# A change to a kernel

A Trainium2 kernel in Tile. Each change is traced through the code before it is run; then its result is given, and at the end why.

## The inputs

The reference program's inputs, by name, type and shape:

~~~text
L0_attn_x: float32 [1, 4096, 256]
L0_attn_Wq: float32 [256, 256]
L0_attn_bq: float32 [256]
L0_attn_Wk: float32 [256, 256]
L0_attn_bk: float32 [256]
L0_attn_Wv: float32 [256, 256]
L0_attn_bv: float32 [256]
L0_attn_Wo: float32 [256, 256]
L0_attn_bo: float32 [256]
L0_attn_dp_w1: float32 [256, 128]
L0_attn_dp_b1: float32 [128]
L0_attn_ln_g: float32 [128]
L0_attn_ln_b: float32 [128]
L0_attn_dp_w2: float32 [128, 1]
L0_attn_dp_b2: float32 [1]
L0_attn_g_w1: float32 [1, 16]
L0_attn_g_b1: float32 [16]
L0_attn_g_w2: float32 [16, 1]
L0_attn_g_b2: float32 [1]
L0_ffn_w_shared_in: float32 [256, 512]
L0_ffn_w_shared_out: float32 [256, 256]
L0_ffn_w1_shared: float32 [256, 512]
L0_ffn_w2: float32 [8, 256, 256]
L0_ffn_w_gate: float32 [256, 8]
L0_ffn_gate_bias: float32 [8]
L0_c: float32 [1, 256]
L0_wmod: float32 [256, 1536]
L1_attn_Wq: float32 [256, 256]
L1_attn_Wk: float32 [256, 256]
L1_attn_Wv: float32 [256, 256]
L1_attn_Wb: float32 [256, 4]
L1_attn_Wgamma: float32 [256, 4]
L1_attn_rot_logit: float32 [4]
L1_attn_conv_q: float32 [256, 4]
L1_attn_conv_k: float32 [256, 4]
L1_attn_conv_v: float32 [256, 4]
L1_attn_o_norm_w: float32 [64]
L1_attn_Wo: float32 [256, 256]
L1_attn_frac_conv_w: float32 [4, 256, 2]
L1_attn_frac_gate_w: float32 [256, 1]
L1_attn_frac_gate_b: float32 [1]
L1_attn_mixer_norm_w: float32 [256]
L1_ffn_weight_q: int8 [256, 256]
L1_ffn_weight_scale: float32 [256]
L1_ffn_bias: float32 [256]
L1_c: float32 [1, 256]
L1_wmod: float32 [256, 1536]
~~~

## The kernel

This version passes the check below. Parts that the changes do not touch are left out, as marked.

~~~python
from contextlib import ExitStack
import concourse.bass as bass
import concourse.tile as tile
from concourse import mybir
from concourse._compat import with_exitstack
F32 = mybir.dt.float32
F32R = mybir.dt.float32r
BF16 = mybir.dt.bfloat16
I8 = mybir.dt.int8
I32 = mybir.dt.int32
AF = mybir.ActivationFunctionType
ALU = mybir.AluOpType
AX = mybir.AxisListType
PSUM = bass.MemoryType.PSUM
P = 128
S = 4096
C = 256
NT = S // P
NB = S // 512
MASKED = -1e30
LN_EPS = 1e-5
V_N = 16 * 17 + 15
AHEAD = 4
HIGH = -4096
ROUND = 12582912.0
K_ID = 0
K_ONE = K_ID + P
K_RANK = K_ONE + 1
K_N = K_RANK + 8
C_QK = 0
C_KQ = C_QK + P
C_N = C_KQ + P
D_INC = 0
D_CH = D_INC + P
D_EYE = D_CH + 4
D_N = D_EYE + 16 * 32
LEAD = 26
RATE = 14 / 15
KEPT = 9
def _constants():
# ... lines 41 to 60 left out
    trig = np.concatenate([np.cos(ang), np.sin(ang)], axis=1).astype(f)
    return {"const_k": k, "const_causal": causal, "const_delta": delta, "const_trig": trig}
def _straightest(low, high):
    path, n = [float(low[0])], len(low) - 1
    while len(path) <= n:
        x, y = len(path) - 1, path[-1]
        least, most, at_least, at_most = -1e9, 1e9, n, n
        for z in range(x + 1, n + 1):
            a, b = (low[z] - y) / (z - x), (high[z] - y) / (z - x)
            if a > most:
                at, slope = at_most, most
                break
            if b < least:
                at, slope = at_least, least
                break
            if a >= least:
                least, at_least = a, z
            if b <= most:
                most, at_most = b, z
        else:
            at, slope = at_least, max(least, 0.0)
        path += [y + slope * (w - x) for w in range(x + 1, at + 1)]
    return path
class _Net:
    def __init__(self, ctx, tc, a, out):
        self.ctx, self.tc, self.nc, self.a, self.out = ctx, tc, tc.nc, a, out
        self.n = 0
    def t(self, pool, shape, tag, dt=F32, bufs=None):
        self.n += 1
        more = {} if bufs is None else {"bufs": bufs}
        return pool.tile(shape, dt, tag=tag, name=f"{tag}_{self.n}", **more)
    def rows(self, pool, vec, n, tag):
        t = self.t(pool, [P, n], tag)
        self.nc.sync.dma_start(out=t, in_=vec.partition_broadcast(P))
        return t
    def cols(self, pool, vec, n, tag):
        t = self.t(pool, [P, n], tag)
        self.nc.sync.dma_start(out=t, in_=vec.rearrange("(k p) -> p k", p=P))
        return t
    def weight(self, pool, w, n, tag):
        t = self.t(pool, [P, 2, n], tag)
        self.nc.sync.dma_start(out=t, in_=w.rearrange("(k p) n -> p k n", p=P))
        return t
    def power(self, pool, src, n, tag):
        r = self.t(pool, [P, n], tag)
        self.nc.gpsimd.tensor_tensor(r, src, self.mhalf[:, 0:n], ALU.pow)
        return r
    def normed(self, pool, x, tag):
        nc = self.nc
# ... lines 110 to 121 left out
    def transposed(self, psum, tag, src, outs, scale, bias):
        nc = self.nc
        for k in range(2):
            ps = self.t(psum, [P, 512], tag)
            for s in range(4):
                nc.tensor.transpose(
                    ps[:, s * P : (s + 1) * P], src[:, s, k * P : (k + 1) * P], self.ident
                )
            nc.scalar.activation(
                outs[k], ps, AF.Identity, bias=bias[:, k : k + 1], scale=scale[:, k : k + 1]
            )
    def mm(self, out, lhsT, rhs, start=True, skip=False):
        self.tc.keep_in_program_order(
            self.nc.tensor.matmul(out, lhsT, rhs, start=start, stop=True, skip_group_check=skip)
        )
    def setup(self):
        nc, a = self.nc, self.a
        self.const = cp = self.ctx.enter_context(self.tc.tile_pool(name="const", bufs=1))
        self.k = self.t(cp, [P, K_N], "k")
        nc.sync.dma_start(out=self.k, in_=a["const_k"])
        self.ident = self.k[:, K_ID : K_ID + P]
        self.identb = self.t(cp, [P, P], "identb", BF16)
        nc.vector.tensor_copy(self.identb, self.ident)
        self.mhalf = self.t(cp, [P, 8], "mhalf")
        nc.vector.memset(self.mhalf, -0.5)
        with self.tc.tile_pool(name="modw", bufs=2) as wp, self.tc.tile_pool(
# ... lines 148 to 150 left out
    def modulation(self, layer, wp, pp):
# ... lines 152 to 161 left out
        ps = self.t(pp, [P, 8], "pc")
        for n, part in enumerate((0, 1, 3, 4)):
            for ch in range(2):
                for k in range(2):
# ... lines 166 to 177 left out
        for part, name in ((2, "ga"), (5, "gb"), (3, "sbr"), (4, "cbr")):
            if layer == 0 and part in (3, 4):
                continue
            pr = self.t(pp, [P, C], "pr")
# ... lines 182 to 188 left out
            elif name == "cbr":
                nc.vector.tensor_scalar(row, pr, 1.0, None, ALU.add)
            else:
                g = self.t(wp, [P, C], "g")
                nc.vector.tensor_copy(g, pr)
# ... lines 194 to 200 left out
            m[name] = row
        return m
    def attention(self):
        nc, tc, a = self.nc, self.tc, self.a
        ap_ = self.ctx_attn
        self.vall = self.t(ap_, [P, NT, V_N], "vall")
        self.kts = [[self.t(ap_, [P, S], f"kt{i}{p}", F32R) for p in range(2)] for i in range(2)]
        for pair in self.kts:
            for kt in pair:
                nc.gpsimd.memset(kt.bitcast(F32), 1.0)
        nc.gpsimd.memset(self.vall, 1.0)
        dp = self.ctx.enter_context(tc.tile_pool(name="halves", bufs=1, space=bass.MemoryType.DRAM))
        self.kd = self.t(dp, [3 * C, S], "kd")
        self.qd = self.t(dp, [3 * C, S], "qd")
        causal = self.t(ap_, [P, C_N], "causal", BF16)
        nc.gpsimd.dma_start(out=causal, in_=a["const_causal"])
        self.masks = []
        for at in (C_QK, C_KQ):
            four = self.t(ap_, [P, 4, P], f"mask{at}", BF16)
            nc.vector.tensor_copy(four, causal[:, at : at + P].unsqueeze(1).to_broadcast([P, 4, P]))
            self.masks.append(four)
        self.mxs = [self.t(ap_, [P, 4, 4, 2 + NB], f"mx{i}") for i in range(2)]
        for m in self.mxs:
            nc.gpsimd.memset(m, MASKED)
        steps = [(0, T) for T in range(4)]
        for g in range(3):
            steps += [(g, 7), (g + 1, 0), (g, 6), (g + 1, 1), (g, 5), (g, 4), (g + 1, 2), (g + 1, 3)]
        self.steps = steps + [(3, T) for T in (7, 6, 5, 4)]
        with ExitStack() as c:
            e = c.enter_context
            self.qp = e(tc.tile_pool(name="q", bufs=AHEAD))
            self.rowp = e(tc.tile_pool(name="rowp", bufs=2))
            self.ps_m = e(tc.tile_pool(name="ps_m", bufs=2, space=PSUM))
            self.order_maxima()
            self.attn_inputs()
            self.pexp = e(tc.tile_pool(name="pexp", bufs=10))
            self.small = e(tc.tile_pool(name="asmall", bufs=2))
            self.ps_e = e(tc.tile_pool(name="ps_e", bufs=3, space=PSUM))
            self.ps_o = e(tc.tile_pool(name="ps_o", bufs=1, space=PSUM))
            self.interleave()
    def order_maxima(self):
        steps = self.steps
        self.halves_of = [2 * (4 * T + 3) for _, T in steps]
        order = []
        for k, n in enumerate(self.halves_of):
            order += [(k, False)] * 3 + ([(k - 1, True)] if k else []) + [(k, False)] * (n - 3)
        order.append((len(steps) - 1, True))
        self.order = order
        self.need = [order.index((k, True)) + 1 for k in range(len(steps))]
        self.first = [order.index((k, False)) for k in range(len(steps))] + [len(order)]
        self.streams, self.q, self.done = {}, {}, 0
    def ahead(self, upto):
        while self.done < upto:
            k, _ = self.order[self.done]
            if k not in self.streams:
                self.streams[k] = iter(self.maxima(*self.steps[k], k))
            next(self.streams[k])()
            self.done += 1
    def interleave(self):
        steps, need, first, order, ahead = self.steps, self.need, self.first, self.order, self.ahead
        start = [sum(self.halves_of[:k]) for k in range(len(steps) + 1)]
        last = {g: max(i for i, step in enumerate(steps) if step[0] == g) for g, _ in steps}
        low, high = [self.done] * (start[-1] + 1), [len(order)] * (start[-1] + 1)
        for k in range(len(steps)):
            for at in range(max(start[k] - 4, 0), len(low)):
                low[at] = max(low[at], need[k])
            for at in range(start[k], start[k + 1] + 1):
                loaded = k + AHEAD - (k > 0 and at < start[k] + 4)
                high[at] = min(high[at], first[min(loaded, len(steps))])
        pace = _straightest(low, [max(h, l) for h, l in zip(high, low)])
        self.load_keys(1)
        values, tail = None, None
        for i, (g, T) in enumerate(steps):
            if i and i + AHEAD - 1 < len(steps):
                self.load_queries(*steps[i + AHEAD - 1])
            for of, at in last.items():
                if at == i - 1 and of + 2 < 4:
                    self.load_keys(of + 2)
            ahead(need[i])
            for n, (logits, made) in enumerate(self.weighted(g, T)):
                for half in range(2):
                    logits[half]()
                    ahead(round(pace[start[i] + 2 * n + half + 1]))
                    if half and tail is not None:
                        tail()
                        tail = None
                    if values is not None:
                        tail = values(half) or tail
                values = made
        values(0)
        values(1)()
    def load_keys(self, g, b=None):
        cols = slice(0, S) if b is None else slice(512 * b, 512 * (b + 1))
        for h in range(4):
            pair, par = divmod(h, 2)
            r = 48 * (4 * g + h)
            self.nc.sync.dma_start(
                out=self.kts[g % 2][pair][64 * par : 64 * par + 48, cols].bitcast(F32),
                in_=self.kd[r : r + 48, cols],
            )
    def load_queries(self, g, T):
        cols = slice(512 * T, 512 * (T + 1))
        qs = [self.t(self.qp, [P, 512], f"q{pair}", F32R) for pair in range(2)]
        for h in range(4):
            pair, par = divmod(h, 2)
            r = 48 * (4 * g + h)
            self.nc.sync.dma_start(
                out=qs[pair][64 * par : 64 * par + 48, :].bitcast(F32), in_=self.qd[r : r + 48, cols]
            )
        self.q[g, T] = qs
    def attn_inputs(self):
        nc, tc, a = self.nc, self.tc, self.a
        m = self.mods[0]
        gate = self.t(self.ctx_attn, [P, NT], "gate")
        with tc.tile_pool(name="aw", bufs=1) as wp, tc.tile_pool(name="ain", bufs=2) as ip, tc.tile_pool(
            name="aps", bufs=4, space=PSUM
        ) as pp:
# ... lines 318 to 343 left out
            for b in range(NB):
                x4 = self.t(ip, [P, 4, C], "x4")
                nc.sync.dma_start(out=x4, in_=xs[:, 4 * b : 4 * b + 4, :])
                self.normed(ip, x4, "a")
                cols = slice(512 * b, 512 * (b + 1))
                hT = self.t(ip, [P, 2, 512], "hT")
                self.transposed(pp, "ps", x4, [hT[:, k, :] for k in range(2)], m["ca"], m["sa"])
# ... lines 351 to 369 left out
                for s2 in range(2):
# ... lines 371 to 377 left out
                    for s in range(2):
                        nc.vector.tensor_tensor(
                            self.values(4 * b + 2 * s2 + s),
                            ps[:, s, :].rearrange("p (h d) -> p h d", d=16),
                            bv.rearrange("p (h d) -> p h d", d=16),
# ... lines 383 to 398 left out
                pd = self.t(pp, [16, 512], "ps")
                nc.tensor.matmul(pd, w2b, gel, start=True, stop=True)
                g16 = self.t(ip, [16, 512], "g16", bufs=1)
                nc.scalar.activation(g16, pd, AF.Gelu, bias=gbias, scale=gw1)
                pg = self.t(pp, [P, 4], "ps")
                for s in range(4):
                    nc.tensor.matmul(
                        pg[:, s : s + 1], g16[:, s * P : (s + 1) * P], gw2, start=True, stop=True
                    )
                nc.vector.tensor_copy(glog[:, 4 * b : 4 * b + 4], pg)
                if 1 <= b <= AHEAD:
                    self.load_queries(*self.steps[b - 1])
                self.ahead(min(self.first[min(b, AHEAD)], self.first[AHEAD] * b // (NB - 1)))
            nc.scalar.activation(gate, glog, AF.Tanh, bias=gb2)
            for n in range(NT):
                v = self.values(n)
                nc.gpsimd.tensor_scalar(v, v, gate[:, n : n + 1], 1.0, ALU.mult, ALU.mult)
    def values(self, n):
        return self.vall[:, n, 0 : 16 * 17].rearrange("p (h d) -> p h d", d=17)[:, :, 0:16]
    def maxima(self, g, T, k):
        nc = self.nc
        kts, qs = self.kts[g % 2], self.q[g, T]
        mx = self.mxs[k % 2]
        pieces = []
        def add(pair, tiles, reduced, masked=False):
            ps = []
            def piece():
                ps.append(self.t(self.ps_m, [P, 2, 512], "m"))
                if masked:
                    for par in range(2):
                        self.mm(
                            ps[0][:, par, :], self.identb, self.masks[0].rearrange("p s k -> p (s k)"), skip=True
                        )
                for s, at, lo, w in tiles:
                    for par in range(2):
                        rows = slice(64 * par, 64 * par + 48)
                        self.mm(
                            ps[0][:, par, at : at + w],
                            qs[pair][rows, s * P : (s + 1) * P],
                            kts[pair][rows, lo : lo + w],
                            start=not masked,
                            skip=masked,
                        )
                reduced(ps[0])
            pieces.append(piece)
        def largest(pair, s, at, w, col):
            def reduced(ps):
                nc.vector.tensor_reduce(
                    mx[:, 2 * pair : 2 * pair + 2, s, col], ps[:, :, at : at + w], AX.X, ALU.max
                )
            return reduced
        def diagonal(pair):
            def reduced(ps):
                nc.vector.tensor_reduce(
                    mx[:, 2 * pair : 2 * pair + 2, :, 0],
                    ps.rearrange("p h (s k) -> p h s k", k=P),
                    AX.X,
                    ALU.max,
                )
            return reduced
        for pair in range(2):
            add(pair, [(s, P * s, 512 * T + P * s, P) for s in range(4)], diagonal(pair), masked=True)
            def both(ps, pair=pair):
                largest(pair, 1, 0, P, 1)(ps)
                largest(pair, 3, P, 3 * P, 1)(ps)
# ... lines 464 to 469 left out
        def halves():
            nm = self.t(self.rowp, [P, 4, 4], "nm")
            nc.vector.tensor_reduce(nm, mx[:, :, :, 0 : 2 + T], AX.X, ALU.max, negate=True)
            hi = pad[:, :, :, 0].rearrange("p s h -> p h s")
            nc.vector.tensor_scalar(hi.bitcast(I32), nm.bitcast(I32), HIGH, None, ALU.bitwise_and)
            nc.vector.tensor_tensor(pad[:, :, :, 1].rearrange("p s h -> p h s"), nm, hi, ALU.subtract)
        last = pieces[-1]
        pieces[-1] = lambda: (last(), halves())
        def queries():
            ps = self.t(self.ps_m, [P, 2, 512], "m")
            for s in range(4):
                self.mm(ps[0:8, 0, s * P : (s + 1) * P], pad[:, s].rearrange("p h z -> p (h z)"), self.ident)
            rows = self.t(self.rowp, [8, 512], "mrow")
            nc.scalar.copy(rows, ps[0:8, 0, :])
            for h in range(4):
                pair, par = divmod(h, 2)
                nc.sync.dma_start(
                    out=qs[pair][64 * par + 48 : 64 * par + 50, :].bitcast(F32), in_=rows[2 * h : 2 * h + 2, :]
                )
        pieces.append(queries)
        return pieces
    def weighted(self, g, T):
        nc = self.nc
        kts, qs = self.kts[g % 2], self.q.pop((g, T))
        po = self.t(self.ps_o, [P, 512], "o")
        units = [((j, 0, 512),) for j in range(4 * T)]
        units.append(tuple((4 * T + r, P * r, P) for r in range(4)))
        units.append(((4 * T, P, 384), (4 * T + 2, 384, P)))
        units.append(((4 * T + 1, 256, 256),))
        def times_values(n, es, half):
            parts, at = [], 0
            for j, lo, w in units[n]:
                parts.append((j, lo, w, at))
                at += w
            if len(parts) == 1:
                j, lo, w, at = parts[0]
                parts = [(j, lo, w // 2, at), (j, lo + w // 2, w // 2, at + w // 2)]
            some = parts[: len(parts) // 2] if half == 0 else parts[len(parts) // 2 :]
            for i, (j, lo, w, at) in enumerate(some):
                for h in range(4):
                    head = 17 * (4 * g + h)
                    self.mm(
                        po[32 * h : 32 * h + 32, lo : lo + w],
                        self.vall[:, j, head : head + 32],
                        es[h][:, at : at + w],
                        start=(n == 0 and i == 0 and half == 0),
                        skip=True,
                    )
            if half == 0 or n + 1 < len(units):
                return None
            ot = self.t(self.small, [P, 512], "ot")
            nc.scalar.copy(ot, po)
            return lambda: self.divided(g, T, ot)
        def logits(n, es, pair):
            masked = n == 4 * T
            pss = [self.t(self.ps_e, [P, 512], "e") for _ in range(2)]
            if masked:
                for ps in pss:
                    self.mm(ps, self.identb, self.masks[1].rearrange("p s k -> p (s k)"), skip=True)
            at = 0
            for j, lo, w in units[n]:
                for par, ps in enumerate(pss):
                    rows = slice(64 * par, 64 * par + 50)
                    self.mm(
                        ps[:, at : at + w],
                        kts[pair][rows, j * P : (j + 1) * P],
                        qs[pair][rows, lo : lo + w],
                        start=not masked,
                        skip=masked,
                    )
                at += w
            for ps in pss:
                e = self.t(self.pexp, [P, 512], "e")
                nc.scalar.activation(e[:, 0:at], ps[:, 0:at], AF.Exp)
                es.append(e)
        for n in range(len(units)):
            es = []
            yield (
                [lambda n=n, es=es, pair=pair: logits(n, es, pair) for pair in range(2)],
                lambda half, n=n, es=es: times_values(n, es, half),
            )
    def divided(self, g, T, ot):
        nc = self.nc
        ps = self.t(self.ps_m, [P, 2, 512], "m")
        pt = ps[:, 0, :].rearrange("p (s h d) -> p s h d", h=4, d=32)
        for s in range(4):
            self.tc.keep_in_program_order(
                nc.tensor.transpose(pt[:, s].rearrange("p h d -> p (h d)"), ot[:, s * P : (s + 1) * P], self.ident)
            )
        rec = self.t(self.small, [P, 4, 4], "rec")
        nc.vector.reciprocal(rec, pt[:, :, :, 16])
        nc.vector.tensor_tensor(
            self.o[:, 4 * T : 4 * T + 4, 64 * g : 64 * (g + 1)].rearrange("p s (h d) -> p s h d", d=16),
            pt[:, :, :, 0:16],
            rec.unsqueeze(3).to_broadcast([P, 4, 4, 16]),
            ALU.mult,
        )
    def mixture(self):
        nc, tc = self.nc, self.tc
        with ExitStack() as c:
            e = c.enter_context
            self.mw = e(tc.tile_pool(name="mw", bufs=1))
            self.ms = e(tc.tile_pool(name="ms", bufs=2))
            self.pa = e(tc.tile_pool(name="mpa", bufs=4, space=PSUM))
            self.pb = e(tc.tile_pool(name="mpb", bufs=4, space=PSUM))
# ... lines 575 to 577 left out
            for b in range(NB):
                ahead = self.before_experts(b + 1) if b + 1 < NB else []
                slots = [0, 0, 1, 2, 3, 5, 7, 7, 9, 10, 10, 11, 12, 13, 14, 15, 16, 17]
                for n, f in enumerate(self.experts(b)):
                    f()
                    while ahead and slots[-len(ahead)] <= n:
                        ahead.pop(0)()
    def halves(self, full, high, low, ordered=True):
        nc = self.nc
        cut = self.t(self.ms, [P, 512], "cut")
        ins = nc.vector.tensor_scalar(cut.bitcast(I32), full.bitcast(I32), HIGH, None, ALU.bitwise_and)
        if ordered:
            self.dv(ins)
        nc.scalar.copy(high, cut)
        nc.gpsimd.tensor_tensor(low, full, cut, ALU.subtract)
    def mixture_weights(self):
# ... lines 594 to 597 left out
        def load(b):
            nc.sync.dma_start(out=self.x[:, 4 * b : 4 * b + 4, :], in_=xs[:, 4 * b : 4 * b + 4, :])
# ... lines 600 to 610 left out
        for name, tag in (("L0_ffn_w_shared_in", "wsi"), ("L0_ffn_w1_shared", "w1s")):
# ... lines 612 to 614 left out
            for k in range(2):
                self.halves(full[:, k], t[:, 0, k], t[:, 1, k], ordered=False)
            w["in"].append(t)
        w["so"] = self.weight(wp, a["L0_ffn_w_shared_out"], C, "wso")
        nc.gpsimd.tensor_tensor(
# ... lines 620 to 623 left out
        for k in range(2):
            for e in range(0, 8, 2):
                es = slice(e, e + 2)
                full = self.t(self.ms, [P, 2, C], "w2f")
                nc.sync.dma_start(
                    out=full,
                    in_=a["L0_ffn_w2"][es, k * P : (k + 1) * P, :].rearrange("e p c -> p e c"),
                )
                nc.vector.tensor_tensor(full, full, gb2, ALU.mult)
                parts = (full, w["2"][:, 0, k, es], w["2"][:, 1, k, es])
                self.halves(*(t.rearrange("p e c -> p (e c)") for t in parts), ordered=False)
        for b in range(1, NB):
            load(b)
    def before_experts(self, b):
# ... lines 638 to 644 left out
        wd = self.t(sp, [P, 4, 8], "wd")
        self.hidden = (hid0, hid1, wd) if b == 0 else self.hidden
        self.following = (hid0, hid1, wd)
        st = self.t(sp, [P, 4, 6], "st")
# ... lines 649 to 652 left out
        def biased(b):
            if b < NB:
                x4 = self.x[:, 4 * b : 4 * b + 4, :]
                nc.gpsimd.tensor_tensor(x4, x4, w["bo"].unsqueeze(1).to_broadcast([P, 4, C]), ALU.add)
        def attended(k):
            ps = self.t(self.pa, [P, 512], "a")
            for s in range(4):
                self.tp(ps[:, s * P : (s + 1) * P], self.o[:, 4 * b + s, k * P : (k + 1) * P], self.ident)
            nc.scalar.copy(oT[:, k, :], ps)
            if k == 0 and b == 0:
                biased(0)
        def projected(half):
            ps = self.t(self.pa, [P, 2, C], "a")
            for s2 in range(2):
                s = 2 * half + s2
                for k in range(2):
                    self.mma(ps[:, s2, :], oT[:, k, s * P : (s + 1) * P], w["o"][:, k, :], k, 2)
            xh = x4[:, 2 * half : 2 * half + 2, :]
            self.dv(nc.vector.tensor_tensor(xh, ps, xh, ALU.add))
            for s in (2 * half, 2 * half + 1):
                self.dv(nc.vector.bn_stats(st[:, s, :], x4[:, s, :]))
        def statistics():
            for s in range(4):
                self.dv(nc.vector.bn_aggr(mv[:, s, :], st[:, s, :]))
            ve = self.t(sp, [P, 4], "ve")
            self.dv(nc.vector.tensor_scalar(ve, mv[:, :, 1], LN_EPS, None, ALU.add))
            nc.gpsimd.tensor_tensor(rs, ve, self.mhalf[:, 0:4], ALU.pow)
            biased(b + 1)
        def applied():
            self.dv(nc.vector.scalar_tensor_tensor(nm, mv[:, :, 0], -1.0, rs, ALU.mult, ALU.mult))
            for s in range(4):
                nc.scalar.activation(
                    xn[:, s, :], x4[:, s, :], AF.Identity, bias=nm[:, s : s + 1], scale=rs[:, s : s + 1]
                )
        def by_channel(k):
            ps = self.t(self.pa, [P, 512], "a")
            for s in range(4):
                self.tp(ps[:, s * P : (s + 1) * P], xn[:, s, k * P : (k + 1) * P], self.ident)
            nc.scalar.activation(
                hT[:, k, :], ps, AF.Identity, bias=m["sb"][:, k : k + 1], scale=m["cb"][:, k : k + 1]
            )
            self.halves(hT[:, k], hs[:, 0, k], hs[:, 1, k])
        def wide(t):
            return t.unsqueeze(2).to_broadcast([P, 4, 8])
        def gate():
            pg = self.t(self.pa, [P, 4, 8], "a")
# ... lines 699 to 708 left out
            ex = self.t(sp, [P, 4, 8], "ex")
            nc.scalar.activation(ex, lg, AF.Exp)
            self.ex = ex
        def chosen():
# ... lines 713 to 720 left out
            for n in range(2):
# ... lines 722 to 725 left out
                self.dv(nc.vector.tensor_tensor(one, one, rank, ALU.mult))
                first = self.t(sp, [P, 4], f"first{n}")
                self.dv(nc.vector.tensor_reduce(first, one, AX.X, ALU.max))
                self.dv(nc.vector.tensor_tensor(one, one, wide(first), ALU.is_equal))
                if n == 0:
                    left = self.t(sp, [P, 4, 8], "left")
                    self.dv(nc.vector.scalar_tensor_tensor(left, one, -2.0, pr, ALU.mult, ALU.add))
                    picked = one
                else:
                    self.dv(nc.vector.tensor_tensor(picked, picked, one, ALU.add))
            self.dv(nc.vector.tensor_tensor(wd, pr, picked, ALU.mult))
        sums = {}
        def hidden(i, hc, second):
            sums[second] = ps = self.t(self.pa, [P, 512], "a")
            cols = slice(second * C + hc * P, second * C + (hc + 1) * P)
            products = [(k, wi, hi) for k in range(2) for wi, hi in ((0, 0), (0, 1), (1, 0))]
            for n, (k, wi, hi) in enumerate(products):
                self.mma(ps, w["in"][i][:, wi, k, cols], hs[:, hi, k, :], n, len(products))
            if not second:
                return
            sl = self.t(sp, [P, 512], "sl")
            nc.scalar.activation(sl, sums[0], AF.Silu)
            if i == 0:
                self.dv(nc.vector.tensor_tensor(hid0[:, hc, :], ps, sl, ALU.mult))
                return
            self.dv(nc.vector.tensor_tensor(sl, ps, sl, ALU.mult))
            self.halves(sl, hid1[:, 0, hc], hid1[:, 1, hc])
# ... lines 753 to 774 left out
        def shared(x, rows):
            ps = self.t(self.pb, [P, C], "b")
            for k in range(2):
                self.mma(ps, hid0[:, k, rows], w["so"][:, k, :], k, 2)
            self.dv(nc.vector.tensor_tensor(x, ps, x, ALU.add))
# ... lines 780 to 801 left out
    def layer1(self):
        nc, tc, a = self.nc, self.tc, self.a
        with ExitStack() as c:
            e = c.enter_context
            self.wp = wp = e(tc.tile_pool(name="lw", bufs=1))
            self.sp = e(tc.tile_pool(name="ls", bufs=2))
            self.kept = e(tc.tile_pool(name="lk", bufs=KEPT))
            self.dp = e(tc.tile_pool(name="ld", bufs=2, space=bass.MemoryType.DRAM))
            self.pf = e(tc.tile_pool(name="lf", bufs=4, space=PSUM))
            self.pw = e(tc.tile_pool(name="lpw", bufs=1, space=PSUM))
# ... lines 812 to 823 left out
            def alone(b):
                while self.solved < b + 1:
                    next(front, None)
                    self.solving()
# ... lines 828 to 831 left out
            for at in back:
# ... lines 833 to 835 left out
                while ahead >= 1.0:
                    next(front, None)
                    ahead -= 1.0
    def stream(self, parts):
        waiting = []
        def later(n, f, quiet=False):
            waiting.append([n, f, quiet])
        def due(step):
            for w in waiting:
                w[0] -= step
            while any(w[0] <= 0 for w in waiting):
                w = next(w for w in waiting if w[0] <= 0)
                waiting.remove(w)
                w[1]()
                if not w[2]:
                    yield None
        for at in parts(later):
            yield at
            yield from due(1)
        while waiting:
            yield from due(1)
    def layer1_weights(self):
# ... lines 858 to 865 left out
        for src, lo, hi in (("Wb", 0, 4), ("Wgamma", 4, 8), ("frac_gate_w", 8, 9)):
# ... lines 867 to 907 left out
        for half in range(2):
# ... lines 909 to 956 left out
        def statistics(ss):
            for s in ss:
                self.dv(nc.vector.bn_stats(st[:, s, :], x4[:, s, :]))
            for s in ss:
                self.dv(nc.vector.bn_aggr(mv[:, s, :], st[:, s, :]))
        def roots():
            ve = self.t(sp, [P, 4], "nve")
            self.dv(nc.vector.tensor_scalar(ve, mv[:, :, 1], LN_EPS, None, ALU.add))
            nc.gpsimd.tensor_tensor(rs, ve, self.mhalf[:, 0:4], ALU.pow)
        def apply():
            self.dv(nc.vector.scalar_tensor_tensor(nm, mv[:, :, 0], -1.0, rs, ALU.mult, ALU.mult))
            self.xn = xn = self.t(sp, [P, 4, C], "nxn", bufs=1)
            for s in range(4):
                nc.scalar.activation(
                    xn[:, s, :], x4[:, s, :], AF.Identity, bias=nm[:, s : s + 1], scale=rs[:, s : s + 1]
                )
        return [lambda: statistics((0, 1)), lambda: statistics((2, 3)), roots, apply]
    def tp(self, out, src, ident):
        self.tc.keep_in_program_order(self.nc.tensor.transpose(out, src, ident))
    def dv(self, ins):
        self.tc.keep_in_program_order(ins)
    def mma(self, out, lhsT, rhs, k, n):
        self.tc.keep_in_program_order(
            self.nc.tensor.matmul(out, lhsT, rhs, start=(k == 0), stop=(k == n - 1))
        )
# ... lines 982 to 1024 left out
        for par in range(2):
# ... lines 1026 to 1058 left out
        by = [self.t(sp, [P, 8, 32, 2], f"by{z}", bufs=1) for z in range(2)]
# ... lines 1060 to 1075 left out
        def turned():
            t = self.t(sp, [P, 8, 64], "turned", bufs=1)
            self.dv(
                nc.vector.tensor_tensor(t[:, :, 0:32], by[0][:, :, :, 0], by[1][:, :, :, 1], ALU.subtract)
            )
            self.dv(nc.vector.tensor_tensor(t[:, :, 32:64], by[1][:, :, :, 0], by[0][:, :, :, 1], ALU.add))
            self.dv(nc.vector.tensor_tensor(rot8, rot8, t, ALU.add))
            kept["sq"] = t
            nc.scalar.activation(t, rot8, AF.Square)
# ... lines 1085 to 1131 left out
        def mixed():
            self.dv(nc.vector.scalar_tensor_tensor(mixer, mixer, rg, w["gmw"], ALU.mult, ALU.mult))
            x = self.x[:, 4 * b + s, :]
            nc.gpsimd.tensor_tensor(x, mixer, x, ALU.add)
# ... lines 1136 to 1142 left out
        ps = [self.t(self.pf, [P, 2, 2, P], "f") for _ in range(2)]
# ... lines 1144 to 1156 left out
    def products(self, n, later):
# ... lines 1158 to 1161 left out
        ps = [self.t(self.pf, [P, 2, P], "f") for _ in range(2)]
        for pair in range(2):
# ... lines 1164 to 1166 left out
        L = self.t(sp, [P, 4, P], "L", bufs=1)
        for par in range(2):
# ... lines 1169 to 1178 left out
    def solve(self, b, later):
        nc, sp, w, Ls = self.nc, self.sp, self.w, self.Ls
        T = self.t(sp, [P, 16, 32], "T", bufs=1)
        nc.scalar.copy(T.rearrange("p m r -> p (m r)"), w["masks"][:, D_EYE:])
        def column(j):
# ... lines 1184 to 1194 left out
            self.dv(nc.vector.tensor_tensor(below, below, step[:, 0:m, 0:n], ALU.subtract))
        def last():
            column(30)
            dU = self.t(self.dp, [4, 4, 4, 32, 32], "dU")
# ... lines 1199 to 1210 left out
        def begin():
            self.columns = [lambda j=j: column(j) for j in range(30)] + [last]
        later(8, begin, quiet=True)
    def solving(self, n=2):
        for f in self.columns[:n]:
            f()
        self.columns = self.columns[n:]
# ... lines 1218 to 1238 left out
    def from_inverse(self, n):
        nc, kept = self.nc, self.tiles[n]
        U = self.U[n % 6]
        ps = self.t(self.pf, [P, 4, P], "f")
# ... lines 1243 to 1303 left out
        ps = [self.t(self.pf, [P, 2, P], "f") for _ in range(2)]
        for pair in range(2):
# ... lines 1306 to 1311 left out
        for par, ps in enumerate(ps):
# ... lines 1313 to 1317 left out
        po = self.t(self.pw, [P, 2, 512], "o")
# ... lines 1319 to 1358 left out
    def normed_outputs(self, n):
        nc, kept = self.nc, self.tiles[n]
        o = kept["o"]
        self.dv(
            nc.vector.tensor_tensor(
                o.rearrange("p (a b) d -> p b a d", b=2),
                kept.pop("po")[:, :, 0:128].rearrange("p b (a d) -> p b a d", d=64),
                kept.pop("ro").rearrange("p (a b) -> p b a", b=2).unsqueeze(3).to_broadcast([P, 2, 2, 64]),
                ALU.mult,
            )
        )
    def outputs_by_channel(self, n):
        nc, kept = self.nc, self.tiles[n]
        ps = self.t(self.pf, [P, 2, P], "f")
        for k in range(2):
            self.tp(ps[:, k, :], kept["o"][:, 2 * k : 2 * k + 2, :].rearrange("p h d -> p (h d)"), self.ident)
        oT = self.t(self.sp, [P, 2, P], "oT")
        nc.scalar.copy(oT, ps)
        kept["oT"] = oT
    def projected(self, n):
        kept = self.tiles[n]
        kept["px"] = ps = self.t(self.pf, [P, C], "f")
        for k in range(2):
            self.mma(ps, kept["oT"][:, k, :], self.w["o"][:, k, :], k, 2)
    def added(self, n):
        nc, sp, kept = self.nc, self.sp, self.tiles[n]
        x = self.x[:, n, :]
        self.dv(nc.vector.tensor_tensor(x, kept.pop("px"), x, ALU.add))
        st = self.t(sp, [P, 6], "yst")
        kept["mv"] = mv = self.t(sp, [P, 2], "ymv")
        self.dv(nc.vector.bn_stats(st, x))
        self.dv(nc.vector.bn_aggr(mv, st))
        ve = self.t(sp, [P, 1], "yve")
        nc.gpsimd.tensor_scalar(ve, mv[:, 1:2], LN_EPS, None, ALU.add)
        kept["rs"] = self.power(sp, ve, 1, "yrs")
    def moved(self, n):
        nc, sp, kept, m = self.nc, self.sp, self.tiles[n], self.mods[1]
        x = self.x[:, n, :]
        kept["y"] = y = self.t(sp, [P, C], "y", bufs=1)
        mean = kept.pop("mv")[:, 0:1]
        self.dv(nc.vector.scalar_tensor_tensor(y, x, mean, m["cbr"], ALU.subtract, ALU.mult))
        self.dv(nc.vector.scalar_tensor_tensor(y, y, kept.pop("rs"), m["sbr"], ALU.mult, ALU.add))
        nc.gpsimd.tensor_tensor(x, x, self.w["bgo"], ALU.add)
        am = self.t(sp, [P, 1], "am")
        self.dv(nc.vector.tensor_reduce(am, y, AX.X, ALU.max, apply_absolute_value=True))
        kept["xs"] = xs = self.t(sp, [P, 1], "xs", bufs=3)
        self.dv(nc.vector.tensor_scalar(xs, am, 1e-6, 1.0 / 127.0, ALU.max, ALU.mult))
    def rounded(self, n):
        nc, sp, kept = self.nc, self.sp, self.tiles[n]
        y = kept.pop("y")
        rq = self.t(sp, [P, 1], "rq")
        self.dv(nc.vector.reciprocal(rq, kept["xs"]))
        self.dv(nc.vector.tensor_scalar(y, y, rq, -128.0, ALU.mult, ALU.max))
        self.dv(nc.vector.tensor_scalar(y, y, 127.0, ROUND, ALU.min, ALU.add))
        kept["xq"] = xq = self.t(sp, [P, C], "xq", BF16)
        self.dv(nc.vector.tensor_scalar(xq, y, ROUND, None, ALU.subtract))
    def rounded_by_channel(self, n):
        nc, kept = self.nc, self.tiles[n]
        ps = self.t(self.pf, [P, 2, P], "f", BF16)
        for k in range(2):
            self.tp(ps[:, k, :], kept["xq"][:, k * P : (k + 1) * P], self.identb)
        kept["xT"] = xT = self.t(self.sp, [P, 2, P], "xT", BF16)
        nc.scalar.copy(xT, ps)
    def multiplied(self, n):
        kept = self.tiles[n]
        kept["pz"] = ps = self.t(self.pf, [P, C], "f")
        for k in range(2):
            self.mma(ps, kept["xT"][:, k, :], self.w["qT"][:, k, :], k, 2)
    def stored(self, n):
        nc, kept = self.nc, self.tiles.pop(n)
        x = self.x[:, n, :]
        z = self.t(self.sp, [P, C], "z", bufs=1)
        self.dv(
            nc.vector.scalar_tensor_tensor(z, kept["pz"], kept["xs"], self.w["wsg"], ALU.mult, ALU.mult)
        )
        nc.gpsimd.tensor_tensor(x, x, z, ALU.add)
        nc.sync.dma_start(out=self.out.rearrange("o (n p) c -> n p (o c)", p=P)[n], in_=x)
@with_exitstack
def two_layers(ctx: ExitStack, tc: tile.TileContext, a: dict, out: bass.AP):
    net = _Net(ctx, tc, a, out)
    net.setup()
    with tc.tile_pool(name="heads", bufs=1) as hp:
        net.o = net.t(hp, [P, NT, C], "o")
        with tc.tile_pool(name="attn", bufs=1) as ap_:
            net.ctx_attn = ap_
            net.attention()
        xp = ctx.enter_context(tc.tile_pool(name="x", bufs=1, side="right"))
        net.x = net.t(xp, [P, NT, C], "x")
        net.mixture()
    net.layer1()
_OUTS = [((1, S, C), "float32")]
def kernel(**inputs):
# ... lines 1451 to 1456 left out
    for name, v in given.items():
# ... lines 1458 to 1461 left out
        args[name] = nc.dram_tensor(
# ... lines 1463 to 1465 left out
    out = nc.dram_tensor("out_0_dram", shape, mybir.dt.from_np(_np.dtype(dtype)), kind="ExternalOutput").ap()
# ... lines 1467 to 1471 left out
~~~

## The check

Each version is built for the chip and then run in the instruction-level simulator with its race detector on. The run must end, and the outputs must be finite and agree with the reference within bounds. A version can fail by a data race, a semaphore race, a deadlock, NaN or inf, wrong values, a read of memory that it has not written, or a refusal by the build. The simulator fills memory that was never written with NaN and refuses most reads of bytes that still belong to an earlier tile. Tile gives a tile its slot at its first write; tiles of one tag take their slots in the order in which the code first writes them, while other ready work may be reordered; a deadlock over slots is found when the kernel is built.

## Change 1, to the kernel above

~~~diff
--- before.py
+++ after.py
@@ -233,7 +233,7 @@
             self.ps_m = e(tc.tile_pool(name="ps_m", bufs=2, space=PSUM))
             self.order_maxima()
             self.attn_inputs()
-            self.pexp = e(tc.tile_pool(name="pexp", bufs=10))
+            self.pexp = e(tc.tile_pool(name="pexp", bufs=13))
             self.small = e(tc.tile_pool(name="asmall", bufs=2))
             self.ps_e = e(tc.tile_pool(name="ps_e", bufs=3, space=PSUM))
             self.ps_o = e(tc.tile_pool(name="ps_o", bufs=1, space=PSUM))
@@ -248,7 +248,7 @@
         self.order = order
         self.need = [order.index((k, True)) + 1 for k in range(len(steps))]
         self.first = [order.index((k, False)) for k in range(len(steps))] + [len(order)]
-        self.streams, self.q, self.done = {}, {}, 0
+        self.streams, self.q, self.done, self.strip = {}, {}, 0, 1
     def ahead(self, upto):
         while self.done < upto:
             k, _ = self.order[self.done]
@@ -269,7 +269,8 @@
                 high[at] = min(high[at], first[min(loaded, len(steps))])
         pace = _straightest(low, [max(h, l) for h, l in zip(high, low)])
         self.load_keys(1)
-        values, tail = None, None
+        ready, coming, credit, tails, made = [], [], 0.0, [], 0
+        self.strip = 1
         for i, (g, T) in enumerate(steps):
             if i and i + AHEAD - 1 < len(steps):
                 self.load_queries(*steps[i + AHEAD - 1])
@@ -277,18 +278,50 @@
                 if at == i - 1 and of + 2 < 4:
                     self.load_keys(of + 2)
             ahead(need[i])
-            for n, (logits, made) in enumerate(self.weighted(g, T)):
-                for half in range(2):
-                    logits[half]()
-                    ahead(round(pace[start[i] + 2 * n + half + 1]))
-                    if half and tail is not None:
-                        tail()
-                        tail = None
-                    if values is not None:
-                        tail = values(half) or tail
-                values = made
-        values(0)
-        values(1)()
+            for n, (logits, values) in enumerate(self.weighted(g, T)):
+                for h in range(4):
+                    logits(h)
+                    credit += len(values) / 4
+                    made += 1
+                    if h == 3:
+                        coming += values
+                    if made % 3:
+                        continue
+                    ahead(round(pace[start[i] + 2 * n + (h + 1) // 2]))
+                    for _ in range(len(tails)):
+                        tails.pop(0)()
+                    some = ready[: int(credit)]
+                    credit -= len(some)
+                    tails += self.times_values(some)
+                    ready = ready[len(some) :] + coming
+                    coming = []
+        for f in tails + self.times_values(ready + coming):
+            f()
+    def times_values(self, some):
+        tails = []
+        while some:
+            step, j, lo, at, es, first, last = some.pop(0)
+            g, T = step
+            w = P
+            if first:
+                self.po = self.t(self.ps_o, [P, 512], "o")
+            po = self.po
+            while not last and some and some[0][0] is step and some[0][1:4] == (j, lo + w, at + w):
+                w, last = w + P, some.pop(0)[6]
+            for h in range(4):
+                head = 17 * (4 * g + h)
+                self.mm(
+                    po[32 * h : 32 * h + 32, lo : lo + w],
+                    self.vall[:, j, head : head + 32],
+                    es[h][:, at : at + w],
+                    start=first,
+                    skip=True,
+                )
+            if last:
+                ot = self.t(self.small, [P, 512], "ot")
+                self.nc.scalar.copy(ot, po)
+                tails.append(lambda g=g, T=T, ot=ot: self.divided(g, T, ot))
+        return tails
     def load_keys(self, g, b=None):
         cols = slice(0, S) if b is None else slice(512 * b, 512 * (b + 1))
         for h in range(4):
@@ -429,8 +462,9 @@
                         self.mm(
                             ps[0][:, par, :], self.identb, self.masks[0].rearrange("p s k -> p (s k)"), skip=True
                         )
+                strips = (1 - self.strip, self.strip)
                 for s, at, lo, w in tiles:
-                    for par in range(2):
+                    for par in strips:
                         rows = slice(64 * par, 64 * par + 48)
                         self.mm(
                             ps[0][:, par, at : at + w],
@@ -491,63 +525,48 @@
     def weighted(self, g, T):
         nc = self.nc
         kts, qs = self.kts[g % 2], self.q.pop((g, T))
-        po = self.t(self.ps_o, [P, 512], "o")
+        step = (g, T)
         units = [((j, 0, 512),) for j in range(4 * T)]
         units.append(tuple((4 * T + r, P * r, P) for r in range(4)))
         units.append(((4 * T, P, 384), (4 * T + 2, 384, P)))
         units.append(((4 * T + 1, 256, 256),))
-        def times_values(n, es, half):
-            parts, at = [], 0
-            for j, lo, w in units[n]:
-                parts.append((j, lo, w, at))
-                at += w
-            if len(parts) == 1:
-                j, lo, w, at = parts[0]
-                parts = [(j, lo, w // 2, at), (j, lo + w // 2, w // 2, at + w // 2)]
-            some = parts[: len(parts) // 2] if half == 0 else parts[len(parts) // 2 :]
-            for i, (j, lo, w, at) in enumerate(some):
-                for h in range(4):
-                    head = 17 * (4 * g + h)
-                    self.mm(
-                        po[32 * h : 32 * h + 32, lo : lo + w],
-                        self.vall[:, j, head : head + 32],
-                        es[h][:, at : at + w],
-                        start=(n == 0 and i == 0 and half == 0),
-                        skip=True,
-                    )
-            if half == 0 or n + 1 < len(units):
-                return None
-            ot = self.t(self.small, [P, 512], "ot")
-            nc.scalar.copy(ot, po)
-            return lambda: self.divided(g, T, ot)
-        def logits(n, es, pair):
+        pss = {}
+        def logits(n, es, h):
             masked = n == 4 * T
-            pss = [self.t(self.ps_e, [P, 512], "e") for _ in range(2)]
-            if masked:
-                for ps in pss:
-                    self.mm(ps, self.identb, self.masks[1].rearrange("p s k -> p (s k)"), skip=True)
+            if h % 2 == 0 or not masked:
+                for h2 in (h, h + 1)[: 1 + masked]:
+                    pss[h2] = self.t(self.ps_e, [P, 512], "e")
+                    if masked:
+                        self.mm(
+                            pss[h2], self.identb, self.masks[1].rearrange("p s k -> p (s k)"), skip=True
+                        )
+            pair, par = divmod(h, 2)
+            rows = slice(64 * par, 64 * par + 50)
+            ps = pss.pop(h)
             at = 0
             for j, lo, w in units[n]:
-                for par, ps in enumerate(pss):
-                    rows = slice(64 * par, 64 * par + 50)
-                    self.mm(
-                        ps[:, at : at + w],
-                        kts[pair][rows, j * P : (j + 1) * P],
-                        qs[pair][rows, lo : lo + w],
-                        start=not masked,
-                        skip=masked,
-                    )
+                self.mm(
+                    ps[:, at : at + w],
+                    kts[pair][rows, j * P : (j + 1) * P],
+                    qs[pair][rows, lo : lo + w],
+                    start=not masked,
+                    skip=masked,
+                )
                 at += w
-            for ps in pss:
-                e = self.t(self.pexp, [P, 512], "e")
-                nc.scalar.activation(e[:, 0:at], ps[:, 0:at], AF.Exp)
-                es.append(e)
-        for n in range(len(units)):
-            es = []
-            yield (
-                [lambda n=n, es=es, pair=pair: logits(n, es, pair) for pair in range(2)],
-                lambda half, n=n, es=es: times_values(n, es, half),
-            )
+            self.strip = par
+            e = self.t(self.pexp, [P, 512], "e")
+            nc.scalar.activation(e[:, 0:at], ps[:, 0:at], AF.Exp)
+            es.append(e)
+        for n, unit in enumerate(units):
+            es, values, at = [], [], 0
+            for j, lo, w in unit:
+                for q in range(0, w, P):
+                    first = n == 0 and at == 0
+                    values.append((step, j, lo + q, at, es, first, False))
+                    at += P
+            if n + 1 == len(units):
+                values[-1] = (*values[-1][:6], True)
+            yield lambda h, n=n, es=es: logits(n, es, h), values
     def divided(self, g, T, ot):
         nc = self.nc
         ps = self.t(self.ps_m, [P, 2, 512], "m")
~~~

### Trace

1. The diff, hunk by hunk.
 - `pexp` goes from 10 to 13 slots of [P, 512] F32, 2 KiB each per partition.
 - `order_maxima` adds `self.strip = 1`.
 - `interleave` replaces the lag of one unit by lists `ready`, `coming`, `tails` and numbers `credit`, `made`. Value products are issued at every third head.
 - A new method `times_values(some)` writes `self.po` (tag "o", 1 bank), reads `vall` and `es`, and copies to `ot`.
 - `maxima` orders its two row halves by `self.strip`.
 - `weighted` now makes one head per `logits(h)` call, from tag "e" of `ps_e` (3 banks), and yields 128-column blocks.

2. Space. `pexp` grows by 6 KiB. The large printed tiles are `kts` 65536, `vall` 32*287*4 = 36736, `o` 32768, `q` 4*2*2048 = 16384 and `pexp` 26624. They come to 178048 bytes; `ot`, the row tiles, the masks, the maxima and the layer rows add about 20 KB. The Trainium skill's SBUF page gives about 208 KiB usable, so roughly 14 KB is left. PSUM holds `ps_m` 2*2 banks, `ps_e` 3 and `ps_o` 1, which is 8. Both close.

3. `strips` in `maxima`. With strip 1 it is (0, 1), with strip 0 it is (1, 0). Both halves are written either way, each `par` in its own bank of the tile. The masks precede them in program order. Closed.

4. `logits` heads. Unmasked, each h allocates `(h, h + 1)[:1]`, so one tile, popped at once. Masked, h = 0 allocates tiles for 0 and 1 and masks both, h = 1 allocates nothing and pops 1, and h = 2 and 3 do the same. Each tile is written before its `Exp`. At most two tiles wait without an `Exp`, and three banks hold them. Closed.

5. Pace indices. `start[i] + 2 * n + (h + 1) // 2` runs from `start[i]` to `start[i] + 2 * len(units)` = `start[i + 1]`, inside `pace`. At step i the limit is at most `first[i + 4]`, and `load_queries(*steps[i + 3])` has been issued at the top of step i, so `self.q` holds what `maxima` asks for. Keys of a group are reloaded at i = 10 for group 2, after all logits of step 9 were issued and before step 13's maxima start. Closed.

6. Block merging. A block is `(step, j, lo, at, es, first, last)`, and `some[0][1:4]` is (j, lo, at). A new unit begins at `at` = 0, while `at + w` is never 0, so blocks of two units never merge. For the full unit the four blocks merge to w = 512 with the start flag of the first. For the unit `((4T, P, 384), (4T+2, 384, P))` three merge and the fourth has another j. Closed.

7. Intended lifetime of `es`. Does a unit get consumed before 13 more exponentials are made? If every ready unit is taken once, unit k, complete at head 4k, is consumed by head 4k + 5 at the latest, and its first tile is 4k - 3. Nine tiles would be live, under 13. That rests on `ready` being advanced, so those lines come next:
```
some = ready[: int(credit)]
credit -= len(some)
tails += self.times_values(some)
ready = ready[len(some) :] + coming
```
`some` is a fresh list, but it is passed by reference, and `times_values` opens with `while some:` and `some.pop(0)`. On return `some` is empty, so `len(some)` in the fourth line is 0. `ready` keeps all its blocks. `credit` was reduced before the call, with the true length.

8. First trips by hand, step 0 = (0, 0), units of 4, 4 and 2 blocks.
 - made = 3: `ready` is empty, credit 3.
 - made = 4: `coming` gets unit 0's 4 blocks.
 - made = 6: nothing is taken, credit 6, `ready` = 4 blocks.
 - made = 8: `coming` gets unit 1.
 - made = 9: credit 8.5; `some` = unit 0's 4 blocks; credit 4.5. The products read e1 to e4. `ready[0:] + coming` = 8 blocks, unit 0 still at the front.
 - made = 12: credit 6; `some` = unit 0's 4 blocks again and 2 of unit 1. The first block has `first` True, so a new `po` is begun and the earlier sum is dropped uncopied.
 - made = 15: step 1's first unit has 4 blocks, so credit is 3; `some` = three blocks of unit 0 again.
 Every later event starts from the same front of the list, and the final `self.times_values(ready + coming)` reads unit 0 once more, then everything else.

9. What does this do to the slots? Tile's release of a tile depends on all its accessors. e1 to e4 are read at 9, 12, 15 and so on up to the last call. The fourteenth tile of tag "e" in `pexp` needs the slot of one of the earlier 13. e1 to e4 have readers up to the end, and e5 to e13 also have readers in the final call, because no block ever leaves `ready`. None of the 13 can be released before the closing products.

10. Can those closing products run first? `self.mm` keeps matmuls in program order, so they stand behind all logits matmuls. Head 14's logits can fill a `ps_e` bank, but its `Exp` must write e14, which has no slot. Three banks of `ps_e` then fill with heads 14, 15 and 16, and head 17's logits wait for a bank. The closing products stand behind them. The cycle is: slot of e1, final matmul on e1, head 17's logits, bank of head 14, `Exp` into e14, slot of e1. Even the 15th-head products cannot help, since later readers remain. Freedom to reorder other work does not break it, because each link is a data, slot or pinned-order dependency.

11. Remaining places. `tails` with `ot` (2 slots) and `po` (1 slot): if every ready unit were taken once, `copy(ot, po)` would come before the next `po`'s first write and the division would run at the next event, so these would be fine. The doubled products would also start partial passes that are thrown away.

12. Weighing. The heads, pace, merging and space hold. The list emptied by `pop(0)` before its length is used keeps every exponential tile alive to the end, and 13 slots face hundreds of tiles. This is certain on every schedule and comes at head 14 of the attention, ahead of any comparison of values. The forecast is a deadlock over slots, found while the kernel is being built.

Verdict before the run: it deadlocks (chance of passing: 2 in 100).

### Result

The version deadlocked.

~~~text
DeadlockException: Deadlock detected!
Tile e_462_2032 (needed by I-2033, InstActivation from kernel.py::558) is waiting for a slot of tag 'e' of pool 'pexp' (bufs=13); all of that tag's slots are held by e_433_1922, e_434_1928, e_437_1938, e_438_1944, e_440_1949, e_442_1954, e_444_1959, e_446_1964, e_448_1968, e_451_1989, e_453_1993, e_455_1997, e_460_2028.
Tile e_468_2055 (needed by I-2056, InstMatmult from kernel.py::135) is waiting for a slot of tag 'e' of pool 'ps_e' (bufs=3); all of that tag's slots are held by e_461_2030, e_463_2034, e_466_2051.
Tile q0_537_2330 (needed by I-2332, InstDMACopy from kernel.py::340) is waiting for a slot of tag 'q0' of pool 'q' (bufs=4); all of that tag's slots are held by q0_182_761, q0_235_1002, q0_283_1212, q0_457_2020.
Tile q1_538_2331 (needed by I-2334, InstDMACopy from kernel.py::340) is waiting for a slot of tag 'q1' of pool 'q' (bufs=4); all of that tag's slots are held by q1_183_762, q1_236_1003, q1_284_1213, q1_458_2021.
If the tiles on a line above must be live at the same time, raise bufs= for their tag or give some of them another tag.
  line 1486, in kernel: with tile.TileContext(nc) as tc:
~~~

## Trying a fix

Steps 7 to 10 found it. Head 14's `Exp` asks for e_462_2032 against 13 held `pexp` slots; e_468_2055 is head 17, against three `ps_e` banks. The q0 and q1 lines follow from it. The repair can keep `some` intact for `ready[len(some) :]`.

~~~diff
--- before.py
+++ after.py
@@ -293,5 +293,5 @@
                     some = ready[: int(credit)]
                     credit -= len(some)
-                    tails += self.times_values(some)
+                    tails += self.times_values(list(some))
                     ready = ready[len(some) :] + coming
                     coming = []
~~~

With a copy consumed, `len(some)` stays true and each block leaves `ready` once. Credit for a unit is fully earned before its blocks become ready, so the next event takes them all: unit k is read by head 4k + 5, at most nine of 13 tiles live. The closing call already gets a fresh list. The remaining risk is a fault beyond head 14: the left-out lines' space, or the new head order against `ps_m`; both counts looked closed. Chance of passing: 90 in 100.

The patched version passed the check.

The run confirms the cure: the build finds slots and the outputs agree with the reference, though the patched version was not run on a chip. The copy lets `len(some)` count the blocks taken, so each block is multiplied once. No order is added and no part of the change is given up. The new head order and `strips` were not tested alone.

## Why change 1 failed

Tile's release of a tile depends on all its accessors, including those issued last; a slot comes free only after the last reader that the code issues. A block left in `ready` is such a reader to come. Before the change no queue was kept: the variable `values` held one unit's closure, used once per half and then replaced, so that unit's `es` got no later reader.

On a chip. The build stops while the instructions are being ordered, so no program exists and nothing reaches a chip.

The trace in hindsight. The forecast was right: steps 7, 9 and 10 decide the case and hold.

The "hundreds of tiles" of step 12 are a loose count: four groups of 136 units with 4 heads each make 2176. Nothing rests on it.

Step 2's "about 20 KB" is an estimate partly over left-out lines. The messages of the failing build speak of slots alone; the patched version has the same pools and was built. The repeated products of steps 8 and 11 are gone from the patched version.

To carry over. When a change passes a list to a helper that changes it in place, check whether the caller still uses that list's length or contents afterwards. Then follow what stays queued to the last reader of each slotted tile.
